# A change to a kernel

A Trainium2 kernel in raw Bass. Each change is traced through the code before it is run; then its result is given, and at the end why.

## The inputs

From the reference program:

~~~python
kernel_name = 'mk_gnn_ffn_d1_gnn_r16_9a5b85'
~~~

The reference program's inputs, by name, type and shape:

~~~text
x: float32 [3125, 256]
src: int32 [103125]
dst: int32 [103125]
L0_gnn_W_in: float32 [256, 256]
L0_gnn_b_in: float32 [256]
L0_gnn_W_out: float32 [256, 256]
L0_gnn_b_out: float32 [256]
L0_ffn_gamma: float32 [256]
L0_ffn_beta: float32 [256]
L0_ffn_Wr: float32 [256, 8]
L0_ffn_br: float32 [8]
L0_ffn_W1: float32 [8, 256, 512]
L0_ffn_b1: float32 [8, 512]
L0_ffn_W2: float32 [8, 512, 256]
L0_ffn_b2: float32 [8, 256]
~~~

## The kernel

This version passes the check below. Parts that the changes do not touch are left out, as marked.

~~~python
from contextlib import ExitStack
import concourse.bass as bass
from concourse import mybir
F32 = mybir.dt.float32
F16 = mybir.dt.float16
I32 = mybir.dt.int32
I16 = mybir.dt.int16
ALU = mybir.AluOpType
ACT = mybir.ActivationFunctionType
AX = mybir.AxisListType
ROUND = 1.5 * 2.0**23
def gnn_ffn(nc, x, src, dst, edges, W_inT, b_in, W_outT, b_out, gamma, beta, Wr, br, W1, b1, W2, b2, out):
    N, D = x.shape
    E = src.shape[0]
    NP = 125
    T = N // NP
# ... lines 17 to 32 left out
    assert N < 2**15 and EC % GRAN == 0
    assert N == NP * T and E % (GRAN * NP) == 0 and (E - SLOTS) % GRAN == 0
    NE, _, H = W1.shape
    HK = H // 128
    TOP = 2
    WP = H // 128
# ... lines 39 to 49 stand in the diff
    EARLY_AT = 2
    XR = 4
    LAG = 3
    HX = 25
    HX_EVERY = 2
    assert N % HX == 0 and T + 1 + HX * HX_EVERY <= 3 * T + 1
    assert FT % FR == 0 and FU < FA - 8
    EU = 5
    PARTS = ((0, (T + 1) // 2), ((T + 1) // 2, T // 2))
    assert EC % EU == 0 and PARTS[0][1] * D <= 7 * 512
# ... lines 60 to 76 left out
    with ExitStack() as ctx:
# ... lines 78 to 82 left out
        REG = 3126
        adj = sb("adj", [128, T * REG], F16)
        v_a = sb("v_a", [128, T * 2 * D], F16)
        v_b = sb("v_b", [128, T * 2 * D], F16)
        ps = ctx.enter_context(nc.psum_tensor("ps", [128, 8, 512], F32))
        def over(buf, at, n, dt, parts=128):
            size = 4 if dt in (F32, I32) else 2
            assert at % size == 0
            v = buf[0:parts, at // 2:at // 2 + n * size // 2]
            return v if dt == F16 else v.bitcast(dt)
        def of_tile(flat, i, u, at, n):
            dt, size = flat.dtype, 2 if flat.dtype == F16 else 4
            tiles = flat.bitcast(mybir.dt.uint8).rearrange("p (i u b) -> p i u b", i=T // WIN, u=WIN)
# ... lines 96 to 113 left out
        at = (T - WIN) * T * NP * 2
        x_flat = over(adj, at, T * D, F32, NP)
        x_all = x_flat.rearrange("p (t f) -> p t f", t=T)
        at = 0
        def take(n, dt, parts=128):
            nonlocal at
            v = over(adj, at, n, dt, parts)
            at += (n * (4 if dt in (F32, I32) else 2) + 3) // 4 * 4
            return v
# ... lines 123 to 125 left out
        at = (WIN * T * NP * 2 + 3) // 4 * 4
# ... lines 127 to 129 left out
        at = digits_at
# ... lines 131 to 137 left out
        at = end
# ... lines 139 to 171 left out
        at = 0
# ... lines 173 to 183 left out
        XW = 2 * D
# ... lines 185 to 201 left out
        def b2_part(part):
            at = XW // 2 + EW
            return ex32[:, part, at:at + D].rearrange("p a w -> p (a w)")
        def taker(buf):
            used = [0]
            def take(n, dt, parts=128):
                v = over(buf, used[0], n, dt, parts)
                used[0] += (n * (4 if dt in (F32, I32) else 2) + 3) // 4 * 4
                assert used[0] <= (T * REG * 2 if buf is adj else T * 2 * D * 2), used
                return v
            return take
# ... lines 213 to 219 stand in the diff
        lg = fa(T * NE, F32, NP).rearrange("p (t e) -> p t e", t=T)
        stats2 = fa(6, F32, NP)
        mv_t = fa(2, F32, NP)
        mv2 = fa(2 * T, F32, NP).rearrange("p (t s) -> p t s", s=2)
        ve2, sd2, rt2 = (fa(WIN, F32, NP) for _ in range(3))
        ve3, sd3, rt3 = (fa(1, F32, NP) for _ in range(3))
        rr = fa(T, F32, NP)
        gb_max = fa(2, F32)
        gb_sq = fa(2, F32)
        xn_sq = fa(2, F32)
        xs_scale = fa(2, F32)
        pow_i = fa(NE, I32)
        pow_j = fa(NE, I32)
# ... lines 233 to 239 stand in the diff
        w_top1, w_top2 = fa(T, F32, NP), fa(T, F32, NP)
# ... lines 241 to 247 stand in the diff
        xs_f = fa(WIN * 2 * D, F16)
        xs_r = [xs_f[0:NP, j * 2 * D:(j + 1) * 2 * D] for j in range(WIN)]
        def in_part(part):
            used = [(part * REG + XW) * 2]
            def take(n, dt, parts=128):
                v = over(adj, used[0], n, dt, parts)
                used[0] += (n * (4 if dt in (F32, I32) else 2) + 3) // 4 * 4
                assert used[0] <= (part + 1) * REG * 2, (part, used[0] - (part + 1) * REG * 2)
# ... lines 256 to 281 stand in the diff
        xT16 = [fc(2 * D, F16).rearrange("k (b s) -> k b s", b=2 * DK) for _ in range(XR)]
        h_g = [fc(H, F32) for _ in range(2)]
        h_hi = [fc(H, F16).rearrange("h (b s) -> h b s", b=HK) for _ in range(FR)]
        h_lo = [fc(H, F16).rearrange("h (b s) -> h b s", b=HK) for _ in range(FR)]
        planes_b = fc(GB * CB * PB, F16, NP).rearrange("p (n y c) -> p n y c", y=PB, c=CB)
        at_y = ((T - 1) * REG + XW) * 2
        y_sb = [over(adj, at_y + r * D * 4, D, F32) for r in range(FR)]
        assert XW + 2 * WIN * D <= REG
        Y_PARTS = ((19, 20, 21, 22, 23), (0, 1, 2, 3, 5))
        y_in = [[over(adj, (Y_PARTS[k][i] * REG + XW) * 2, WIN * D, F32, NP).rearrange("p (t f) -> p t f", t=WIN) for k in range(TOP)]
# ... lines 292 to 311 left out
        S = {n: sem(n) for n in names}
# ... lines 313 to 320 left out
        yc_in = [[sem(f"y{k}_in{i}") for i in range(NB)] for k in range(TOP)]
# ... lines 322 to 326 left out
        DIGITS_AT, KEYS_AT, FIRST_AT, DEGREES_AT = 3, 3, 5, 4
        ROOTS = ((0, 2 * WIN), (2 * WIN, T))
# ... lines 329 to 334 stand in the diff
            w = (u - d) % WIN
            group = i + (u - d - w) // WIN
            return PRIOR[w][0] * group + PRIOR[w][1]
        def need(eng, s, value):
            if not (isinstance(value, int) and value <= 0):
                eng.wait_ge(s, value)
        def loaded(table, most):
            def load(j, eng):
                _, values = nc.values_load_multi_w_load_instructions(
# ... lines 344 to 392 left out
        def step_groups(eng, s, t0, t1, tiles):
            first, end = t0 // WIN, t1 // WIN
            if s > 0:
                loop(eng, first, NE // 2, lambda i: tiles(i, True))
                first = NE // 2
# ... lines 398 to 417 left out
        def _(sp):
# ... lines 419 to 427 left out
            def step(s, t0, t1):
                raw, lo16 = w_spare(step_dest(s))
                if s > 0:
                    sp.wait_ge(S["tile_ps"], s * T)
# ... lines 432 to 435 left out
                def tiles(i, pieces):
                    for u in range(WIN):
# ... lines 438 to 446 left out
                        if pieces and u < WP:
                            sp.wait_ge(S["piece_used"], (s - 1) * NE // 2 * WP + i * WP + (u + 1))
                            piece, shape, b = w_half(s, i, u)
                            to = raw[u % 2]
                            sp.dma_start(to if b == 1 else to.rearrange(shape, b=b), piece).then_inc(piece_in[u % 2], 16)
# ... lines 452 to 485 left out
            def body(i, u, has):
# ... lines 487 to 495 left out
                if has_unit(i, u):
                    e, layer = (u - 1) // 2, (u - 1) % 2
                    part = bass.ds(WIN * i - WIN + PARTS_W[e][layer], 1)
                    if u == 1:
                        sp.wait_ge(S["tile_ps"], LAST + 5 * i)
                        for k in range(2):
                            row = b2[bass.ds(2 * i - 2 + k, 1), :].broadcast_to([128, D])
                            sp.dma_start(b2_part(bass.ds(WIN * i - WIN + PARTS_W[k][0], 1)), row).then_inc(S["b2_in"], 16)
# ... lines 504 to 527 left out
        def _(pool):
# ... lines 529 to 535 left out
            g.iota(iota_x, [[1, 128], [0, SL]], base=0, channel_multiplier=0,
                   allow_small_or_imprecise_dtypes=True).then_inc(S["iotas"], 1)
# ... lines 538 to 544 left out
            def sums(n, done):
# ... lines 546 to 548 left out
                pool.wait_ge(S["hx_ok"], done + 16)
                g.dma_start(hx_dram[part, :], x[part, :], max_dma_last_dim=8192, accum_op=ALU.add).then_inc(S["hx_ok"], 16)
                pool.wait_ge(S["hx_ok"], done + 32)
                g.dma_start(hx_dram[part, :], bass.AP(b_out.tensor, 0, [[0, rows], [1, D]]), accum_op=ALU.add).then_inc(S["hx_ok"], 16)
                pool.wait_ge(S["hx_ok"], done + 48)
            for slot in range(3):
                pool.wait_ge(h_out[slot], H_OUT[slot])
            for n in range(HX):
                pool.wait_ge(S["tile_ps"], T + 1 + n * HX_EVERY)
# ... lines 558 to 597 left out
                    sums(n, 48 * (HX + n))
                pool.wait_ge(S["hx_ok"], 96 * HX)
            pool.wait_ge(S["term_ok"], 1)
# ... lines 601 to 607 stand in the diff
            g.iota(p_plus1, [[0, 1]], base=1, channel_multiplier=1, allow_small_or_imprecise_dtypes=True).then_inc(S["bo_mat"], 1)
# ... lines 609 to 626 stand in the diff
                    pool.wait_ge(S["b1_top_ok"], 1)
                    g.partition_all_reduce(b1_all, b1_top, 128, bass.bass_isa.ReduceOp.max).then_inc(S["b1_all_ok"], 1)
            def add_beta(w, slot):
# ... lines 630 to 632 left out
            for r in range(WIN):
                pool.wait_ge(xs_out[r], 16 * (TA // WIN))
            pool.wait_ge(S["idx_ok"], 1)
# ... lines 636 to 664 left out
            pool.wait_ge(S["idx_ok"], 2)
# ... lines 666 to 672 left out
        def _(act):
# ... lines 674 to 682 left out
            def roots(k):
                t0, t1 = ROOTS[k]
                act.wait_ge(S["stats_ok"], k + 1)
                a.activation(rstd[0:NP, t0:t1], ve[0:NP, t0:t1], ACT.Sqrt).then_inc(S["std_ok"], 1)
# ... lines 687 to 710 left out
            def window(r, i, u, slot=None):
# ... lines 712 to 714 left out
                row = bass.ds(r, 1) if not isinstance(r, int) else slice(r, r + 1)
# ... lines 716 to 734 left out
            def high(n0, s, i, u, bank):
                n = n0 + WIN * i + u
                act.wait_ge(S["tile_ps"], n + 1)
# ... lines 738 to 759 left out
            def step(n0, s, t0, t1):
                raw, _ = w_spare(step_dest(s))
                def tiles(i, pieces):
# ... lines 763 to 781 left out
            def body(i, u, has):
# ... lines 783 to 792 left out
                if has(0):
                    act.wait_ge(S["tile_ps"], n + 1)
# ... lines 795 to 806 left out
            def transposed_rows(w, k, used, bank=None):
                act.wait_ge(S["xnT_ps"], w + 1)
                need(act, S["lg_ps"], used)
                a.activation(xnT[k], ps[:, 3 + k if bank is None else bank, 0:DK * 128].rearrange("k (b p) -> k b p", b=DK)[:, :, 0:NP], ACT.Copy).then_inc(S["xnT_ok"], 1)
            def by_partition(planes, n, tiles, done):
                act.wait_ge(S["rt_by_c"], done + 1)
                by_p = planes[:, n, 0:tiles, :]
                a.activation(by_p, by_p, ACT.Copy, scale=p_plus1[0:NP, 0:1]).then_inc(S["rt_done"], 1)
# ... lines 815 to 830 left out
            def between(j):
                if 1 <= j <= WIN:
                    w = T - WIN - 1 + j
                    transposed_rows(w, tail_twin(w), w - 1, ROWS_BANK)
                if j < WIN - 2:
                    high_rows(T - 3 + j, j + 2, NB - 1)
                if j == 13:
                    by_partition(planes_b, 0, FB, GA)
                    by_partition(planes_b, 1, FB, GA + 1)
                if j == 14:
                    by_partition(planes_b, 2, FB, GA + 2)
                    by_partition(planes_b, 3, FB, GA + 3)
                if j == 15:
                    by_partition(planes_b, 4, FB, GA + 4)
                if j == FA + 4:
                    act.wait_ge(S["ex_in"], 1)
                    a.activation(ex2, m2, ACT.Exp).then_inc(S["ex_ok"], 1)
            def transposed(j):
                act.wait_ge(S["xg_T"], j + 1)
                need(act, S["ffn_h"], j - XR + 1)
                a.activation(xT16[j % XR], ps[:, j % 2, :].bitcast(F16)[:, 0:2 * D].rearrange("k (b s) -> k b s", b=2 * DK),
# ... lines 852 to 855 left out
            for j in range(FT):
                e_next = experts(j + 1, act) if j + 1 < FT and j + 1 != FA else None
# ... lines 858 to 877 left out
        def _(dve):
# ... lines 879 to 886 left out
            for j in range(COARSE):
                v.tensor_scalar(above[:, j, :], iota_g[0:NP, :], key[0:NP, j:j + 1], None, ALU.is_gt).then_inc(S["above_ok"], 1)
            v.tensor_scalar(ident_16, iota_row, iota_col, None, ALU.is_equal)
            v.tensor_scalar(ident, iota_row, iota_col, None, ALU.is_equal).then_inc(S["ident_ok"], 1)
            def statistics(t0, t1):
# ... lines 892 to 899 left out
                v.tensor_scalar(ve[0:NP, t0:t1], mv[0:NP, t0:t1, 1], 1e-5, None, ALU.add).then_inc(S["stats_ok"], 1)
            def roots(k):
                t0, t1 = ROOTS[k]
# ... lines 903 to 930 left out
            def normalise(n):
                t0, m = PAIRS[n]
                need(dve, S["xT_ps"], n - 2)
                for k in range(m):
                    v.tensor_scalar(x_n[n % 3][0:NP, k * D:(k + 1) * D], x_all[:, t0 + k, :], mv[0:NP, t0 + k, 0:1], rstd[0:NP, t0 + k:t0 + k + 1],
                                    ALU.subtract, ALU.mult).then_inc(S["xn_ok"], 1)
            def features(n):
                t, m = PAIRS[n]
                dve.wait_ge(S["hi_act"], n + 1)
                v.scalar_tensor_tensor(va[:, t:t + m, D:2 * D], h_f[n % 3][0:NP, 0:m * D].rearrange("p (t f) -> p t f", t=m), scale[0:NP, 0:1],
                                       va[:, t:t + m, 0:D], ALU.mult, ALU.subtract).then_inc(S["v_ready"], m)
# ... lines 942 to 964 left out
            def one_hots(r, i, u):
# ... lines 966 to 968 left out
                v.tensor_tensor(one_hot_bq[RB[u]], iota_x[:, None, :, :].broadcast_to(pairs),
                                mine[:, :, None, :].broadcast_to(pairs), ALU.is_equal).then_inc(S["oh_ready"], 1)
            def total(n0, s, i, u, bank):
# ... lines 972 to 974 left out
                v.scalar_tensor_tensor(t_hi[0:NP, :], ps[0:NP, bank, D:2 * D], cinv[0:NP, s, bass.ds(t, 1)], t_hi[0:NP, :],
                                       ALU.mult, ALU.add).then_inc(S["psum_read"], 1)
# ... lines 977 to 983 left out
            def result(s, i, u, dest):
# ... lines 985 to 990 left out
                v.tensor_tensor(lo, t_hi[0:NP, :], hi, ALU.subtract).then_inc(S["v_ready"], 1)
# ... lines 992 to 1035 left out
            dve.sem_inc(S["psum_read"], 5)
# ... lines 1037 to 1040 left out
            def early_low(i, u):
                dve.wait_ge(S["early_hi"], WIN * i + u + 1)
                v.tensor_tensor(v_early[RB[u]][:, D:2 * D], t_hi[0:NP, :], v_early[RB[u]][:, 0:D], ALU.subtract).then_inc(S["v_ready"], 1)
# ... lines 1044 to 1072 left out
            def step(s, dest, t0, t1):
                raw, lo16 = w_spare(step_dest(s))
                def tiles(i, pieces):
                    for u in range(WIN):
# ... lines 1077 to 1079 left out
                        if pieces and u < WP:
# ... lines 1081 to 1085 left out
                            else:
                                dve.wait_ge(S["piece_hi"], count - NE * 2 * 2 + 1)
                                v.scalar_tensor_tensor(lo16, raw[u % 2], sw[:, bass.ds((s - 3) * NE + 2 * i + u // 2, 1)],
                                                       w_hi16[:, :], ALU.mult, ALU.subtract).then_inc(S["piece_used"], 1)
# ... lines 1090 to 1105 left out
            with dve.If(fast == 0):
# ... lines 1107 to 1110 left out
                with dve.Fori(0, STEPS) as s:
                    for part, (t0, count) in enumerate(PARTS):
                        with dve.Fori(0, EC // EU) as i:
                            for u in range(EU):
                                dve.wait_ge(S["e_mm"], s * (2 * EC) + i * EU + (part * EC + u + 1))
                                v.tensor_scalar(oh_e[u][:, 0:count, :], node[:, t0:t0 + count, :], dst_e[:, bass.ds(i * EU + u, 1)], None,
                                                ALU.is_equal).then_inc(S["e_oh"], 1)
# ... lines 1118 to 1163 left out
            def logits(w, k, bank=None):
                dve.wait_ge(S["lg_ps"], w + 1)
                v.tensor_tensor(rows(lg, w), ps[0:NP, 5 + k if bank is None else bank, 0:NE], br_bc[0:NP, :], ALU.add).then_inc(S["lg_ok"], 1)
            def tail_logits(w):
                logits(w, tail_twin(w), LOGITS_BANK)
            def first_choice(t0, t1):
                lg_, tmp, hot, e8 = lg[:, t0:t1, :], tmp1[:, t0:t1, :], oh1[:, t0:t1, :], along_tiles(iota_e8, t1 - t0)
                v.tensor_reduce(m1[:, t0:t1], lg_, AX.X, ALU.max)
                v.drain()
                one_hot(hot, lg_, m1[:, t0:t1], n1[:, t0:t1], tmp, e8)
                v.scalar_tensor_tensor(tmp2[:, t0:t1, :], hot, -3e38, lg_, ALU.mult, ALU.add)
                v.drain()
            def second_choice(t0, t1):
                lg_, tmp, hot, e8 = tmp2[:, t0:t1, :], tmp1[:, t0:t1, :], oh2[:, t0:t1, :], along_tiles(iota_e8, t1 - t0)
                v.tensor_reduce(m2[:, t0:t1], lg_, AX.X, ALU.max)
# ... lines 1179 to 1185 stand in the diff
                v.tensor_tensor(tmp, logits_, m[:, :, None].broadcast_to(tmp.shape), ALU.is_equal)
                v.drain()
                v.tensor_tensor(tmp, tmp, e8, ALU.mult)
                v.drain()
                v.tensor_reduce(n, tmp, AX.X, ALU.min)
# ... lines 1191 to 1226 stand in the diff
                v.tensor_scalar(ends_a[:, 1:NE + 1], ends_of(tiles_a), float(FA), None, ALU.min)
                v.drain()
                v.tensor_tensor(k_a, ends_a[:, 1:NE + 1], ends_a[:, 0:NE], ALU.subtract)
                v.tensor_scalar(base_128, ends_a[:, 0:NE], 128.0, None, ALU.mult)
                v.drain()
                v.tensor_scalar(k_128, k_a, 128.0, None, ALU.mult)
                v.drain()
                tmp = tmp1[:, 0:TA, :]
                v.tensor_tensor(tmp, rank[:, 0:TA, :], along_tiles(k_128, TA), ALU.is_ge)
                v.drain()
                v.scalar_tensor_tensor(tmp, tmp, FAR, rank[:, 0:TA, :], ALU.mult, ALU.add)
                v.drain()
                v.tensor_tensor(tmp, tmp, along_tiles(base_128, TA), ALU.add)
                v.drain()
                for k, oh in enumerate((oh1, oh2)):
                    v.tensor_tensor(sum_a[:, 0:TA, :], oh[:, 0:TA, :], tmp, ALU.mult)
# ... lines 1243 to 1253 stand in the diff
                v.tensor_scalar(totals, totals, ROUND, ROUND, ALU.add, ALU.subtract)
                v.drain()
                v.tensor_tensor(tiles_a, totals, k_a, ALU.subtract)
                v.drain()
                ends = ends_of(tiles_a)
                v.tensor_tensor(totals, ends, totals, ALU.subtract)
                v.drain()
                v.tensor_scalar(base_128, totals, 128.0, 128.0 * FA, ALU.mult, ALU.add)
                v.drain()
                return ends
            def places_b():
# ... lines 1265 to 1271 left out
                first = s_top.rearrange("p (k t) -> p k t", k=TOP)[:, :, 0:TA]
                v.tensor_tensor(first, first, s_top_a[:, 0:TOP * TA].rearrange("p (k t) -> p k t", k=TOP), ALU.min)
                v.drain()
            def slots(top, tiles):
                n = TOP * tiles
                v.tensor_tensor(s_all[:, 0:tiles], top[:, 0:tiles], top[:, tiles:n], ALU.min)
                v.tensor_tensor(s_all[:, tiles:n], top[:, 0:tiles], top[:, tiles:n], ALU.max)
                v.drain()
                v.tensor_scalar(s_tile[:, 0:n], s_all[:, 0:n], 1.0 / 128, 1.0 / 256 - 0.5, ALU.mult, ALU.add)
                v.drain()
                v.tensor_scalar(s_tile[:, 0:n], s_tile[:, 0:n], ROUND, ROUND, ALU.add, ALU.subtract)
                v.drain()
                v.scalar_tensor_tensor(s_pin[:, 0:n], s_tile[:, 0:n], -128.0, s_all[:, 0:n], ALU.mult, ALU.add)
                v.drain()
# ... lines 1286 to 1297 stand in the diff
                v.tensor_tensor(le_tiles[:, 0:count, :], tile_row[:, 0:count, None].broadcast_to([128, count, NE]),
                                ends[:, None, :].broadcast_to([128, count, NE]), ALU.is_ge)
                v.drain()
                v.tensor_reduce(expert[:, 0:count], le_tiles[:, 0:count, :], AX.X, ALU.add)
                v.drain()
                v.tensor_scalar(expert[:, 0:count], expert[:, 0:count], float(NE - 1), None, ALU.min)
                v.drain()
                v.tensor_copy(exp_of[:, first:first + count], expert[:, 0:count])
                v.tensor_scalar(empty[:, 0:count], expert[:, 0:count], 0.5, -0.25, ALU.mult, ALU.add)
                v.drain()
                v.tensor_scalar(empty[:, 0:count], empty[:, 0:count], ROUND, ROUND, ALU.add, ALU.subtract)
                v.drain()
                v.scalar_tensor_tensor(part_of[:, first:first + count], empty[:, 0:count], 3.0, expert[:, 0:count], ALU.mult, ALU.add)
                v.drain().then_inc(S["tables_ok"], 1)
            def rows_of(table, first, count):
                p_, c_, t_, b_, no = (r[:, 0:count] for r in (tok_p, tok_c, tok_t, dest, empty))
                v.tensor_scalar(p_, table[:, 0:count], -1.0, 0.0, ALU.add, ALU.max)
                v.scalar_tensor_tensor(no, table[:, 0:count], 0.0, spare_row[:, first:first + count], ALU.is_equal, ALU.mult)
                v.tensor_copy(c_, table[:, count:2 * count])
                v.drain()
                v.tensor_scalar(b_, c_, float(T), None, ALU.is_ge)
                v.drain()
                v.scalar_tensor_tensor(t_, b_, -float(T), c_, ALU.mult, ALU.add)
                v.scalar_tensor_tensor(b_, b_, float(N), no, ALU.mult, ALU.add)
                v.drain()
                v.scalar_tensor_tensor(idx_g[:, first:first + count], t_, float(NP), p_, ALU.mult, ALU.add)
                v.scalar_tensor_tensor(p_, p_, float(T), t_, ALU.mult, ALU.add)
                v.drain()
                v.tensor_tensor(idx_s[:, first:first + count], p_, b_, ALU.add)
                v.drain().then_inc(S["idx_ok"], 1)
            def low_tile():
                v.tensor_tensor(swap, s_top[:, 0:T], s_all[:, 0:T], ALU.subtract)
                v.tensor_reduce(low_top, s_tile[:, 0:T], AX.X, ALU.max)
                v.drain().then_inc(S["low_in"], 1)
                v.tensor_scalar(swap, swap, 0.0, None, ALU.is_gt)
# ... lines 1333 to 1369 left out
            def low_rows(w, slot):
                dve.wait_ge(S["xhi_ok"], w + 1)
                xs = xs_r[slot]
                v.scalar_tensor_tensor(xs[:, D:2 * D], xn2[slot], xs_scale[0:NP, 0:1], xs[:, 0:D],
                                       ALU.mult, ALU.subtract).then_inc(S["xs_ok"], 1)
            def body(i, u, has):
# ... lines 1376 to 1397 left out
                    normalise2(w, u, rr[:, bass.ds(w, 1)])
                if has(6):
# ... lines 1400 to 1407 stand in the diff
                                           ALU.mult, ALU.add).then_inc(S["psum_read"], 1)
                    v.drain()
# ... lines 1410 to 1413 left out
                    v.scalar_tensor_tensor(x1[:, bass.ds(m, 1), :].rearrange("p a f -> p (a f)"), t_hi[0:NP, :], scale[0:NP, 1:2],
                                           h_ring[0:NP, u % 2, :], ALU.mult, ALU.add).then_inc(S["h_used"], 1)
# ... lines 1416 to 1435 stand in the diff
            v.tensor_copy(rows(mv2, last), mv_t)
            v.tensor_scalar(ve3, mv_t[:, 1:2], 1 + 1e-5, 1e-5 ** 2, ALU.mult, ALU.add)
# ... lines 1438 to 1451 left out
            ends_b = []
            def between(j):
# ... lines 1454 to 1459 left out
                if j == 7:
                    v.drain()
# ... lines 1462 to 1485 stand in the diff
                if j == 16:
                    dve.wait_ge(S["tok_ps"], 2)
                    rows_of(ps[:, 6, 0:PB], FA, FB)
                if j == 18:
                    low_count()
                if j == FA + 8:
# ... lines 1492 to 1494 left out
            def hidden(j, b, e, part):
# ... lines 1496 to 1501 left out
                v.scalar_tensor_tensor(hl, h_g[r], sh[:, bass.ds(e, 1)], hh, ALU.mult, ALU.subtract).then_inc(S["hs_ok"], 1)
# ... lines 1503 to 1521 left out
        def _(pe):
            te = nc.tensor
# ... lines 1524 to 1594 left out
            def group(r):
                for w in range(WIN):
                    n = WIN * (r - 1) + w
                    for u in range(WIN):
                        windows(r, w, u)
                        parts = (0, 0, 0, 8, 16, T) if w == 0 else (0, 5, 10, 15, 20, T)
                        if parts[u] == 0 and parts[u + 1] > 0:
                            if w == 0:
                                pe.wait_ge(S["win_out"], T * r)
                            pe.wait_ge(S["psum_read"], n + 5 if w == 0 else n + 4)
# ... lines 1605 to 1607 left out
                    last.then_inc(S["tile_ps"], 1)
# ... lines 1609 to 1612 left out
            te.matmul(ps[0:1, 7, 0:1], in_windows[0:NP, :], ones_col[0:NP, :], start=True, stop=True).then_inc(S["cover_ps"], 1)
            pe.wait_ge(S["win_out"], NR * T)
            def step(n0, s, source, t0, t1):
                def tiles(i):
                    for u in range(WIN):
                        t = WIN * i + u
                        n = n0 + t
                        pe.wait_ge(S["psum_read"], n + 1)
# ... lines 1621 to 1626 left out
                        last.then_inc(S["tile_ps"], 1)
# ... lines 1628 to 1634 left out
            with pe.If(fast == 0):
                pe.wait_ge(S["psum_read"], LAST + 5)
# ... lines 1637 to 1639 left out
                with pe.Fori(0, STEPS) as s:
                    for part, (t0, count) in enumerate(PARTS):
# ... lines 1642 to 1645 left out
                        with pe.Fori(0, EC // EU) as i:
                            for u in range(EU):
                                pe.wait_ge(S["e_oh"], s * (2 * EC) + i * EU + (part * EC + u + 1))
                                pe.wait_ge(e_gathered[u], s * (32 * EC // EU) + i * 16 + (part * 16 * EC // EU + 16))
                                for t in range(count):
                                    te.matmul(ps[0:NP, t // 2, t % 2 * D:(t % 2 + 1) * D], oh_e[u][:, t, :], rows_e[u], start=False, stop=False)
                                    last = te.matmul(ps[0:NP, 7, t:t + 1], oh_e[u][:, t, :], ones_e, start=False, stop=False)
                                last.then_inc(S["e_mm"], 1)
                        for b, n in banks:
                            last = te.matmul(ps[0:NP, b, 0:n], zeros_e[:, 0:NP], zeros_e[:, 0:n], start=False, stop=True)
# ... lines 1656 to 1668 stand in the diff
                        last = te.matmul(ps[0:NP, RB[u], :], of_tile(adj[0:NP, 0:ADJ], i, u, a * NP, NP),
                                         vb[:, a, :], start=(a == 0), stop=(a == T - 1))
                    last.then_inc(S["tile_ps"], 1)
                if isinstance(i, int) and m == 0:
# ... lines 1673 to 1675 left out
                if has(7):
                    if isinstance(i, int) and m == 7:
                        pe.wait_ge(S["f_const"], 80)
                    logits(m - 7, twin(u, 7), earlier(m, u, 7))
            def transposed_rows(w, slot, k, used, bank=None):
                pe.wait_ge(S["xn2_ok"], w + 1)
                need(pe, S["xnT_ok"], used)
                for b in range(DK):
                    last = te.transpose(ps[:, 3 + k if bank is None else bank, b * 128:b * 128 + NP], xn2[slot][:, b * 128:(b + 1) * 128], ident2[0:NP, 0:NP])
                last.then_inc(S["xnT_ps"], 1)
            def logits(w, k, used, bank=None):
                pe.wait_ge(S["xnT_ok"], w + 1)
                need(pe, S["lg_ok"], used)
                for b in range(DK):
# ... lines 1690 to 1704 stand in the diff
                logits(w, tail_twin(w), w, LOGITS_BANK)
            pe.wait_ge(S["lg_ok"], T - 8)
            tail_rows(T - 6)
            logits(T - 7, tail_twin(T - 7), T - 8, LOGITS_BANK)
            pe.wait_ge(S["psum_read"], LAST + T + 5)
            def between(j):
                if 1 <= j <= 5:
# ... lines 1712 to 1723 stand in the diff
                    positions(6, 0, planes_b, oh_pos_b, (2, 4), False, False, GA)
                if j == 17:
                    positions(6, 0, planes_b, oh_pos_b, (4, 5), False, True, GA).then_inc(S["tok_ps"], 1)
                    pe.wait_ge(S["low_in"], 1)
                    te.transpose(ps[0:1, 7, 320:320 + NP], low_top, ident2[0:NP, 0:NP]).then_inc(S["low_ps"], 1)
            def tables_ready():
                pe.wait_ge(S["tables_ok"], 2)
            pe.wait_ge(S["tables_ok"], 1)
            pe.wait_ge(S["w_in"], 16 * 2 * NE)
            def transposed(j):
# ... lines 1734 to 1737 left out
                for b in range(2 * DK):
                    last = te.transpose(ps[:, r, :].bitcast(F16)[:, b * 128:(b + 1) * 128], x_g[u][:, b * 128:(b + 1) * 128], ident16)
# ... lines 1740 to 1809 left out
        args.append(nc.dram_tensor(name, a.shape, mybir.dt.from_np(a.dtype), kind="ExternalInput").ap())
# ... lines 1811 to 1816 left out
~~~

## The check

Each version is built for the chip and then run in the instruction-level simulator with its race detector on. The run must end, and the outputs must be finite and agree with the reference within bounds. A version can fail by a data race, a semaphore race, a deadlock, NaN or inf, wrong values, a read of memory that it has not written, or a refusal by the build. The simulator fills memory that was never written with NaN and refuses most reads of bytes that still belong to an earlier tile.

## Change 1, to the kernel above

~~~diff
--- before.py
+++ after.py
@@ -39,11 +39,12 @@
     WH = DK * H // 2
     assert DK * H == WP * D and STEPS - 2 == NE // 2 and WP <= WIN - 1 and NE // 2 < WIN and 2 * WH == HK * D
     FT = (TOP * N + NE * 127) // 128
-    TA = 15
+    TA = 13
+    CA = 13
     FA = (TOP * TA * NP - NE * 127 + 127) // 128
     FB = FT - FA
     CB = 10
-    assert T * TOP % CB == 0 and TA * TOP % CB == 0
+    assert T * TOP % CB == 0 and TA * TOP % CA == 0
     FAR = 128.0 * 2048
     FU = 8
     FR = 4
@@ -213,7 +214,7 @@
         fa = taker(v_a)
         ident2 = fa(128, F32)
         ident16 = fa(128, F16)
-        ones2 = fa(128, F32)
+        ones2 = fa(128, F16)
         ga_bc, be_bc = fa(D, F32), fa(D, F32)
         wr_sb = fa(DK * NE, F32).rearrange("k (b e) -> k b e", b=DK)
         br_bc = fa(NE, F32)
@@ -233,7 +234,7 @@
         sh, ih, g1, g2 = (fa(NE, F32) for _ in range(4))
         b1T = fa(NE * HK, F32)
         b1_top, b1_all = fa(NE, F32), fa(NE, F32)
-        tri = fa(NP, F32, NP)
+        half_tri = fa(128, F16, NP)[:, 0:NP]
         iota_e8 = fa(NE, F32, NP)
         tile_row, spare_row = fa(FT, F32), fa(FT, F32)
         p_plus1 = fa(1, F32)
@@ -241,7 +242,8 @@
         idx_g, idx_s = fa(FT, I32), fa(FT, I32)
         exp_of, part_of = fa(FT, I32), fa(FT, I32)
         low_scatters = fa(1, I32, 1)
-        oh1, oh2, tmp1, tmp2, both, rank = (fa(T * NE, F32, NP).rearrange("p (t e) -> p t e", t=T) for _ in range(6))
+        oh1, oh2, tmp1, tmp2, rank = (fa(T * NE, F32, NP).rearrange("p (t e) -> p t e", t=T) for _ in range(5))
+        both = fa(T * NE, F16, NP).rearrange("p (t e) -> p t e", t=T)
         m1, m2, n1, ex2, den, swap, w_a, w_b = (fa(T, F32, NP) for _ in range(8))
         xn2 = [fa(D, F32, NP) for _ in range(WIN)]
         xnT = [fa(DK * NP, F32).rearrange("k (b p) -> k b p", b=DK) for _ in range(2)]
@@ -256,26 +258,28 @@
                 return v
             return take
         p4, p19, p20, p21, p22, p23 = (in_part(part) for part in (4, 19, 20, 21, 22, 23))
-        GA, GB = TOP * TA // CB, TOP * T // CB
+        GA, GB = TOP * TA // CA, TOP * T // CB
         PA, PB = 2 * FA, 2 * FB
-        def by_position(take):
-            return take(128 * CB, F16, NP).rearrange("p (x c) -> p x c", c=CB)
-        oh_pos_a = [by_position(p4), by_position(p4), by_position(p19)]
-        oh_pos_b = oh_pos_a[0:2] + [oh_pos_a[2], over(adj, (19 * REG + XW) * 2 + 256 * CB, 128 * CB, F16, NP).rearrange("p (x c) -> p x c", c=CB),
-                                    by_position(p23)]
-        planes_a = p19(GA * CB * PA, F16, NP).rearrange("p (n y c) -> p n y c", y=PA, c=CB)
-        iota_xc = by_position(p22)
-        sum_a, sum_b = (p20(T * NE, F32, NP).rearrange("p (t e) -> p t e", t=T) for _ in range(2))
+        def by_position(take, c):
+            return take(128 * c, F16, NP).rearrange("p (x c) -> p x c", c=c)
+        a4, a19 = in_part(4), in_part(19)
+        oh_pos_a = [by_position(a4, CA), by_position(a19, CA)]
+        planes_a = a4(GA * CA * PA, F16, NP).rearrange("p (n y c) -> p n y c", y=PA, c=CA)
+        oh_pos_b = [by_position(take, CB) for take in (p4, p4, p19, p19, p23)]
+        iota_xa = by_position(p21, CA)
+        iota_xc = by_position(p22, CB)
+        sum_a = p20(T * NE, F32, NP).rearrange("p (t e) -> p t e", t=T)
         s_top, s_top_a, s_all, s_tile, s_pin = (p20(T * TOP, F32, NP) for _ in range(5))
         pin16, tile16, chunk16 = (p20(T * TOP, F16, NP).rearrange("p (n c) -> p n c", c=CB) for _ in range(3))
-        chunk16_a = p20(TA * TOP, F16, NP).rearrange("p (n c) -> p n c", c=CB)
-        per_p = p20(2 * NE, F32, NP).rearrange("p (a e) -> p a e", a=2)
-        totals, tiles_a, tiles_b, tiles_c, k_a, k_128, base_128 = (p20(NE, F32) for _ in range(7))
+        chunk16_a = p20(TA * TOP, F16, NP).rearrange("p (n c) -> p n c", c=CA)
+        pin16_a, tile16_a = (row.rearrange("p n c -> p (n c)")[:, 0:GA * CA].rearrange("p (n c) -> p n c", c=CA) for row in (pin16, tile16))
+        ones_8 = p20(NE, F32)
+        totals, tiles_a, tiles_b, k_a, k_128, base_128 = (p20(NE, F32) for _ in range(6))
         ends_a = p20(NE + 1, F32)
         low_top = p20(1, F32, NP)
         low_end = p20(1, F32, 1)
         tok_p, tok_c, tok_t, dest, empty, expert = (p21(FB, F32) for _ in range(6))
-        le_tiles = p21(FB * NE, F32).rearrange("p (j e) -> p j e", e=NE)
+        le_tiles = p22(FB * NE, F32).rearrange("p (j e) -> p j e", e=NE)
         fc = taker(v_b)
         assert FU == 8
         x_g = [over(adj, ((9 if u < 4 else 14) * REG + XW) * 2 + u % 4 * 4 * D, 2 * D, F16) for u in range(FU)]
@@ -329,6 +333,7 @@
         PRIOR = [(2, 0), (2, 0), (1, 0), (2, 1), (2, 1)]
         LAST = (STEPS - 1) * T
         ROWS_BANK, LOGITS_BANK = 6, 7
+        POS_BANK, POS_AT = 7, 300
         def ring(d, u):
             return RB[(u - d) % WIN]
         def uses(i, u, d):
@@ -601,7 +606,7 @@
             g.memset(ident2, 0.0)
             g.memset(ident16, 0.0)
             g.memset(ones2, 1.0)
-            g.memset(tri, 1.0)
+            g.memset(half_tri, 0.5)
             g.iota(iota_e8, [[1, NE]], base=-NE, channel_multiplier=0, allow_small_or_imprecise_dtypes=True)
             g.iota(tile_row, [[1, FT]], base=0, channel_multiplier=0, allow_small_or_imprecise_dtypes=True)
             g.iota(spare_row, [[1, FT]], base=TOP * N, channel_multiplier=0, allow_small_or_imprecise_dtypes=True)
@@ -609,18 +614,22 @@
             pool.wait_ge(S["bo_mat"], 1)
             g.affine_select(out=ident2, in_=ident2, compare_op=ALU.not_equal, fill=1.0, base=0, pattern=[[-1, 128]], channel_multiplier=1)
             g.affine_select(out=ident16, in_=ident16, compare_op=ALU.not_equal, fill=1.0, base=0, pattern=[[-1, 128]], channel_multiplier=1)
-            g.affine_select(out=tri, in_=tri, compare_op=ALU.is_gt, fill=0.0, base=0, pattern=[[1, NP]],
+            g.affine_select(out=half_tri, in_=half_tri, compare_op=ALU.is_gt, fill=0.0, base=0, pattern=[[1, NP]],
                             channel_multiplier=-1).then_inc(S["pool_const"], 1)
             pool.wait_ge(S["f_const"], 80)
             def body(i, u, has):
                 m = 5 * i + u
                 if has(5):
                     add_beta(m - 5, u)
+                if isinstance(i, int) and m == T - 4:
+                    pool.wait_ge(S["tile_ps"], LAST + T - 3)
+                    g.iota(iota_xa, [[1, 128], [0, CA]], base=0, channel_multiplier=0, allow_small_or_imprecise_dtypes=True)
+                    g.memset(ones_8, 1.0)
+                    g.iota(chunk16_a.rearrange("p n c -> p (n c)"), [[T, TOP], [1, TA]], base=0, channel_multiplier=0,
+                           allow_small_or_imprecise_dtypes=True).then_inc(S["rt_const"], 1)
                 if isinstance(i, int) and m == T - 3:
                     pool.wait_ge(S["tile_ps"], LAST + T - 2)
                     g.iota(iota_xc, [[1, 128], [0, CB]], base=0, channel_multiplier=0, allow_small_or_imprecise_dtypes=True)
-                    g.iota(chunk16_a.rearrange("p n c -> p (n c)"), [[T, TOP], [1, TA]], base=0, channel_multiplier=0,
-                           allow_small_or_imprecise_dtypes=True)
                     g.iota(chunk16, [[CB, T * TOP // CB], [1, CB]], base=0, channel_multiplier=0,
                            allow_small_or_imprecise_dtypes=True).then_inc(S["rt_const"], 1)
                 if isinstance(i, int) and m == WIN - 1:
@@ -1179,7 +1188,7 @@
                 v.drain()
                 one_hot(hot, lg_, m2[:, t0:t1], n1[:, t0:t1], tmp, e8)
                 v.tensor_tensor(both[:, t0:t1, :], oh1[:, t0:t1, :], hot, ALU.add)
-                v.drain()
+                v.drain().then_inc(S["cnt_in"], 1)
             def along_tiles(row, count):
                 return row[0:NP, None, :].broadcast_to([NP, count, NE])
             def one_hot(out_, logits_, m, n, tmp, e8):
@@ -1191,36 +1200,16 @@
                 v.drain()
                 v.tensor_tensor(out_, e8, n[:, :, None].broadcast_to(tmp.shape), ALU.is_equal)
                 v.drain()
-            def counts(part, t0, t1):
-                v.tensor_reduce(per_p[:, part, :], both[:, t0:t1, :].rearrange("p t e -> p e t"), AX.X, ALU.add).then_inc(S["cnt_in"], 1)
-            def prefix(t0, t1):
-                src_, d = both, 1
-                bufs = [sum_a, sum_b]
-                while d < t1 - t0:
-                    dst_ = bufs[0]
-                    v.tensor_tensor(dst_[:, t0 + d:t1, :], src_[:, t0 + d:t1, :], src_[:, t0:t1 - d, :], ALU.add)
-                    v.tensor_copy(dst_[:, t0:t0 + d, :], src_[:, t0:t0 + d, :])
-                    v.drain()
-                    src_, d = dst_, 2 * d
-                    bufs = bufs[::-1]
-                v.tensor_tensor(rank[:, t0:t1, :], src_[:, t0:t1, :], both[:, t0:t1, :], ALU.subtract)
-                v.drain()
             def ends_of(count):
-                src_, d = count, 1
-                bufs = [tiles_b, tiles_c]
-                while d < NE:
-                    dst_ = bufs[0]
-                    v.tensor_tensor(dst_[:, d:NE], src_[:, d:NE], src_[:, 0:NE - d], ALU.add)
-                    v.tensor_copy(dst_[:, 0:d], src_[:, 0:d])
-                    v.drain()
-                    src_, d = dst_, 2 * d
-                    bufs = bufs[::-1]
-                return src_
+                v.tensor_tensor_scan(tiles_b, ones_8, count, 0.0, ALU.mult, ALU.add)
+                v.drain()
+                return tiles_b
             def place_a():
                 dve.wait_ge(S["cnt_ok"], 1)
                 v.memset(ends_a[:, 0:1], 0.0)
-                v.tensor_tensor(rank[:, 0:TA, :], rank[:, 0:TA, :], along_tiles(ps[:, 7, 0:NE], TA), ALU.add)
-                v.tensor_scalar(totals, ps[:, 7, 8:8 + NE], 1.0 / 128, 1.0 / 256 - 0.5, ALU.mult, ALU.add)
+                dve.wait_ge(S["rt_const"], 1)
+                v.tensor_copy(rank[:, 0:TA, :], ps[0:NP, 7, 0:TA * NE].rearrange("p (t e) -> p t e", e=NE))
+                v.tensor_scalar(totals, ps[:, 7, 256:256 + NE], 1.0 / 128, 1.0 / 256 - 0.5, ALU.mult, ALU.add)
                 v.drain()
                 v.tensor_scalar(tiles_a, totals, ROUND, ROUND, ALU.add, ALU.subtract)
                 v.drain()
@@ -1243,11 +1232,10 @@
                     v.drain()
                     v.tensor_reduce(s_top_a[:, k * TA:(k + 1) * TA], sum_a[:, 0:TA, :], AX.X, ALU.add)
                     v.drain()
-                slots(s_top_a, TA)
             def place_b():
                 dve.wait_ge(S["cnt_ok"], 2)
-                v.tensor_tensor(rank[:, TA:T, :], rank[:, TA:T, :], along_tiles(ps[:, 7, 300:300 + NE], T - TA), ALU.add)
-                v.tensor_scalar(totals, ps[:, 7, 308:308 + NE], 127.0, 1.0 / 128, ALU.add, ALU.mult)
+                v.tensor_copy(rank[:, TA:T, :], ps[0:NP, 7, 0:(T - TA) * NE].rearrange("p (t e) -> p t e", e=NE))
+                v.tensor_scalar(totals, ps[:, 7, 256:256 + NE], 127.0, 1.0 / 128, ALU.add, ALU.mult)
                 v.drain()
                 v.tensor_scalar(totals, totals, 1.0 / 256 - 0.5, None, ALU.add)
                 v.drain()
@@ -1286,12 +1274,12 @@
                 v.tensor_copy(pin16.rearrange("p n c -> p (n c)")[:, 0:n], s_pin[:, 0:n])
                 v.tensor_copy(tile16.rearrange("p n c -> p (n c)")[:, 0:n], s_tile[:, 0:n])
                 v.drain()
-            def one_plane(planes, n, first, count, oh, chunk):
+            def one_plane(planes, n, first, count, oh, iota, tiles, pins, chunk):
                 def along(row, width):
-                    return row[:, n:n + 1, :].broadcast_to([NP, width, CB])
+                    return row[:, n:n + 1, :].broadcast_to([NP, width, row.shape[2]])
                 by_p, by_c = planes[:, n, 0:count, :], planes[:, n, count:2 * count, :]
-                v.tensor_tensor(by_p, iota_xc[:, first:first + count, :], along(tile16, count), ALU.is_equal)
-                v.tensor_tensor(oh, iota_xc, along(pin16, 128), ALU.is_equal)
+                v.tensor_tensor(by_p, iota[:, first:first + count, :], along(tiles, count), ALU.is_equal)
+                v.tensor_tensor(oh, iota, along(pins, 128), ALU.is_equal)
                 v.drain()
                 v.tensor_tensor(by_c, by_p, along(chunk, count), ALU.mult).then_inc(S["rt_by_c"], 1)
             def experts_of(count, ends, first):
@@ -1400,8 +1388,7 @@
                     low_rows(m - 6, (u - 6) % WIN)
                 if isinstance(i, int) and m == T - 1:
                     dve.wait_ge(S["tok_ps"], 1)
-                    rows_of(ps[:, 2, 0:PA], 0, FA)
-                    experts_of(FA, ends_a[:, 1:NE + 1], 0)
+                    rows_of(ps[:, POS_BANK, POS_AT:POS_AT + PA], 0, FA)
                 if has(0):
                     dve.wait_ge(S["hi_ok"], n + 1)
                     v.scalar_tensor_tensor(t_hi[0:NP, :], ps[0:NP, RB[u], D:2 * D], cinv[0:NP, STEPS - 1, bass.ds(m, 1)], t_hi[0:NP, :],
@@ -1416,20 +1403,16 @@
                     v.drain()
                 if isinstance(i, int) and m == WIN - 1:
                     scales()
-                if isinstance(i, int) and m == T - 5:
-                    first_choice(0, TA - 2)
-                if isinstance(i, int) and m == T - 4:
-                    second_choice(0, TA - 2)
-                if isinstance(i, int) and m == T - 3:
-                    first_choice(TA - 2, TA)
-                    second_choice(TA - 2, TA)
-                    counts(0, 0, TA)
-                    prefix(0, TA)
-                if isinstance(i, int) and m == T - 2:
+                if isinstance(i, int) and m == TA + 7:
+                    first_choice(0, TA)
+                    second_choice(0, TA)
+                if isinstance(i, int) and m == TA + 8:
                     place_a()
-                    dve.wait_ge(S["rt_const"], 1)
+                if isinstance(i, int) and m == TA + 9:
+                    slots(s_top_a, TA)
                     for c in range(GA):
-                        one_plane(planes_a, c, 0, FA, oh_pos_a[c], chunk16_a)
+                        one_plane(planes_a, c, 0, FA, oh_pos_a[c], iota_xa, tile16_a, pin16_a, chunk16_a)
+                    experts_of(FA, ends_a[:, 1:NE + 1], 0)
             last_step(dve, body)
             last = T - 1
             statistics2(last)
@@ -1462,24 +1445,21 @@
                     first_choice(TA, T)
                 if j == 8:
                     second_choice(TA, T)
-                    counts(1, TA, T)
-                if j == 9:
                     v.tensor_tensor(m2, m2, m1, ALU.subtract)
                     v.drain().then_inc(S["ex_in"], 1)
-                    prefix(TA, T)
-                if j == 10:
+                if j == 9:
                     ends_b.append(place_b())
                     places_b()
                 if j == 11:
                     slots(s_top, T)
                 if j == 12:
-                    one_plane(planes_b, 0, FA, FB, oh_pos_b[0], chunk16)
-                    one_plane(planes_b, 1, FA, FB, oh_pos_b[1], chunk16)
+                    one_plane(planes_b, 0, FA, FB, oh_pos_b[0], iota_xc, tile16, pin16, chunk16)
+                    one_plane(planes_b, 1, FA, FB, oh_pos_b[1], iota_xc, tile16, pin16, chunk16)
                 if j == 13:
-                    one_plane(planes_b, 2, FA, FB, oh_pos_b[2], chunk16)
-                    one_plane(planes_b, 3, FA, FB, oh_pos_b[3], chunk16)
+                    one_plane(planes_b, 2, FA, FB, oh_pos_b[2], iota_xc, tile16, pin16, chunk16)
+                    one_plane(planes_b, 3, FA, FB, oh_pos_b[3], iota_xc, tile16, pin16, chunk16)
                 if j == 14:
-                    one_plane(planes_b, 4, FA, FB, oh_pos_b[4], chunk16)
+                    one_plane(planes_b, 4, FA, FB, oh_pos_b[4], iota_xc, tile16, pin16, chunk16)
                     low_tile()
                 if j == 15:
                     experts_of(FB, ends_b[0], FA)
@@ -1656,13 +1636,32 @@
                         last.then_inc(S["e_acc"], 1)
             pe.wait_ge(S["term_ok"], 1)
             pe.wait_ge(S["psum_read"], LAST + 5)
+            def positions(bank, col, planes, hots, groups, first, ends, done):
+                for n in range(*groups):
+                    pe.wait_ge(S["rt_done"], done + n + 1)
+                    for c in range(hots[n].shape[2]):
+                        last = te.matmul(ps[:, bank, col:col + planes.shape[2]], hots[n][:, :, c], planes[:, n, :, c],
+                                         start=(first and n == groups[0] and c == 0), stop=(ends and n == groups[1] - 1 and c == hots[n].shape[2] - 1))
+                return last
+            def ranks(t0, t1):
+                at = ps[0:NP, 7, 0:(t1 - t0) * NE]
+                te.matmul(at, half_tri, both[:, t0:t1, :].rearrange("p t e -> p (t e)"), start=True, stop=False)
+                for d in range(1, t1):
+                    t = max(d, t0)
+                    te.matmul(at[:, (t - t0) * NE:(t1 - t0) * NE], ones2[0:NP, 0:NP], both[:, t - d:t1 - d, :].rearrange("p t e -> p (t e)"),
+                              start=False, stop=False)
+                te.matmul(at, half_tri, both[:, t0:t1, :].rearrange("p t e -> p (t e)"), start=False, stop=True)
+                for t in range(t1):
+                    last = te.matmul(ps[:, 7, 256:256 + NE], ones2[0:NP, :], both[:, t, :], start=(t == 0), stop=(t == t1 - 1))
+                last.then_inc(S["cnt_ok"], 1)
             def body(i, u, has):
                 m = 5 * i + u
                 n = LAST + m
-                if isinstance(i, int) and m == T - 1:
+                if isinstance(i, int) and m == TA + 9:
                     pe.wait_ge(S["cnt_in"], 1)
-                    te.matmul(ps[0:NP, 7, 0:NE], tri, per_p[:, 0, :], start=True, stop=True)
-                    te.matmul(ps[:, 7, 8:8 + NE], ones2[0:NP, :], per_p[:, 0, :], start=True, stop=True).then_inc(S["cnt_ok"], 1)
+                    ranks(0, TA)
+                if isinstance(i, int) and m == TA + 11:
+                    positions(POS_BANK, POS_AT, planes_a, oh_pos_a, (0, GA), True, True, 0).then_inc(S["tok_ps"], 1)
                 if has(0):
                     pe.wait_ge(S["psum_read"], n + 4)
                     for a in range(T):
@@ -1690,15 +1689,6 @@
                     last = te.matmul(ps[0:NP, 5 + k if bank is None else bank, 0:NE], xnT[k][:, b, :], wr_sb[:, b, :], start=(b == 0), stop=(b == DK - 1))
                 last.then_inc(S["lg_ps"], 1)
             last_step(pe, body)
-            def positions(bank, col, planes, hots, groups, first, ends, done):
-                for n in range(*groups):
-                    pe.wait_ge(S["rt_done"], done + n + 1)
-                    for c in range(CB):
-                        last = te.matmul(ps[:, bank, col:col + planes.shape[2]], hots[n][:, :, c], planes[:, n, :, c],
-                                         start=(first and n == groups[0] and c == 0), stop=(ends and n == groups[1] - 1 and c == CB - 1))
-                return last
-            pe.wait_ge(S["psum_read"], LAST + T + 3)
-            positions(2, 0, planes_a, oh_pos_a, (0, GA), True, True, 0).then_inc(S["tok_ps"], 1)
             def tail_rows(w):
                 transposed_rows(w, w % WIN, tail_twin(w), w, ROWS_BANK)
             def tail_logits(w):
@@ -1712,12 +1702,9 @@
                     tail_rows(T - 6 + j)
                 if 2 <= j <= 7:
                     tail_logits(T - 8 + j)
-                if j == 10:
+                if j == 9:
                     pe.wait_ge(S["cnt_in"], 2)
-                    te.matmul(ps[0:NP, 7, 300:300 + NE], tri, per_p[:, 1, :], start=True, stop=False)
-                    te.matmul(ps[0:NP, 7, 300:300 + NE], ones2[0:NP, 0:NP], per_p[:, 0, :], start=False, stop=True)
-                    te.matmul(ps[:, 7, 308:308 + NE], ones2[0:NP, :], per_p[:, 1, :], start=True, stop=False)
-                    te.matmul(ps[:, 7, 308:308 + NE], ones2[0:NP, :], per_p[:, 0, :], start=False, stop=True).then_inc(S["cnt_ok"], 1)
+                    ranks(TA, T)
                 if j == 15:
                     positions(6, 0, planes_b, oh_pos_b, (0, 2), True, False, GA)
                 if j == 16:
~~~

### Trace

1. Hunks, in order.
- Constants: `TA = 13`, `CA = 13`.
- `ones2` becomes F16. `tri` becomes `half_tri` (F16, 0.5). `both` becomes F16.
- Parts 4 and 19 to 22 of `adj` are laid out again: `a4`, `a19`, `iota_xa`, `pin16_a`, `ones_8`; `le_tiles` moves to part 22.
- `POS_BANK, POS_AT = 7, 300`.
- Pool: `half_tri` setup; a block at m = T-4; `rt_const` now raised twice.
- DVE: `cnt_in` moves to the drain of `second_choice`; `counts` and `prefix` go; `ends_of` is a scan; `place_a`, `place_b` and `one_plane` change; `rows_of` reads bank 7; the schedule moves.
- PE: `positions` moves and `ranks` is new. Both run inside the last step, at m = 22 and m = 24; the bank 2 block and its wait go.

2. Sizes. The window lists and `N == NP * T` give T = 25, WIN = 5, N = 3125. `XW + 2 * WIN * D <= REG` fits D = 256, so XW = 512. The 8-column logits and the table widths fit NE = 8. FA = (3250 - 889)//128 = 18, FT = 56, FB = 38, GA = 2, PA = 36, PB = 76. `FU < FA - 8` is 8 < 10. A part holds (3126 - 512)*2 = 5228 bytes. `a4` takes 128*13*2 = 3328 plus 2*13*36*2 = 1872, that is 5200: it fits by 28 bytes. Two `oh_pos_b` take 5120. Part 21 takes 3328 + 6*152 = 4240; part 22 takes 2560 + 1216 = 3776.

3. Are these parts free when written? A part t is read by the last-step matmuls of tile t. Pool waits `LAST + T - 3`, so tile 21 is done before `iota_xa` and `ones_8`; `iota_xc` waits for tile 22. DVE reaches `place_a` (m = 21) after `hi_ok` of tile 21, and `le_tiles` in part 22 at m = 22 after that of tile 22. `oh_pos_b` overlays `oh_pos_a` and `planes_a`, but DVE has passed `tok_ps` 1 at m = 24, after PE's reads. Closed.

4. `ranks(0, 13)`. The two `half_tri` products sum to the strict lower-triangle count of a tile. For d = 1, t = 1..12 receive `both[t-1]`; for d = 12 only t = 12 receives `both[0]`. For `ranks(13, 25)`, d = 1 starts at t = 13 and d = 24 gives t = 24 tile 0. Each tile gets every earlier tile once. The first matmul sets the bits of all 104 (or 96) columns, so later ones add. The totals matmul at column 256 clears bank 7's bits only after the rank group has ended. Small integers and 0.5 are exact in F16. The rank order is now tile by tile, still a bijection per expert. Values hold.

5. `ends_of`: the scan computes 1*state + count, a prefix sum, in SBUF. `ones_8` is written by Pool before `rt_const` 1, which `place_a` waits for before the scan. `pin16_a` and `tile16_a` are flat views of the 26 values that `slots(s_top_a, 13)` writes. Closed.

6. Does `iota_xc`, now covered by `rt_const` 2, lack a wait? DVE only waits for 1, and reads it at j = 12. Pool issues it at m = 22, before `add_beta` 18 at m = 23. Each Q7 core takes its instructions in order by the Trainium skill's GPSIMD page, so an increment after the later instruction covers the earlier one. PE's `transposed_rows` waits on `xn2_ok`, and DVE's tail logits wait on PE. If `add_beta` raises `xn2_ok`, the chain orders it; its body is left out. No fault is shown.

7. Cycle at m = 20 to 24? DVE raises `cnt_in` at m = 20; PE waits for it at the top of m = 22, needing no later DVE work; DVE waits `cnt_ok` at the end of m = 21. PE's m = 24 waits `rt_done` 2, from ACT. ACT's `by_partition` calls on `planes_a` are left out; a call after the wait for tile 24's `tile_ps` would close a cycle. Likewise FA fell from 22 to 18, while PE's `tok_ps` 2 stays at j = 17; a transpose of tile 18 issued earlier would need `idx_ok` 2, which needs it. That PE loop is left out. Neither can be settled here.

8. Bank 7. `rows_of(ps[:, POS_BANK, POS_AT:POS_AT + PA], 0, FA)` is read by DVE at m = 24 with three instructions. Earlier the table was in bank 2, and the tail logits used bank 7. What keeps PE's next bank 7 write after these reads? After `last_step` PE does:
`pe.wait_ge(S["lg_ok"], T - 8)`, `tail_rows(T - 6)`, `logits(T - 7, tail_twin(T - 7), T - 8, LOGITS_BANK)`.
The last writes columns 0:8 of bank 7. The wait `psum_read` at `LAST + T + 5` stands after it, so it orders nothing for this write.

9. Does `lg_ok` 17 imply that `rows_of` has read? First choice of rows 0..12 at m = 20 shows that DVE has done logits of row m-8 by then; at m = 24 that is row 16, the seventeenth. The lines after `has(6)` leave little room for it: only four lines stand hidden inside the `x1` block, and the tail of the body is printed. So logits most likely come among the lines before `normalise2`, ahead of `rows_of`. The exact line is left out. `lg_ok` 17 can then be met before the reads.

10. The other waits on that path: `xn2_ok` 20 follows `normalise2` of row 19 and `add_beta(m - 5)`, both ahead of `rows_of`; `xnT_ok` 19 is ACT's copy of row 18. None follows `rows_of` in the printed code. PE's own tile 24 wait, `psum_read` at n + 4, covers only tile 22 by the offset that `LAST + T + 5` implies.

11. Is time enough? After `positions` PE runs 25 matmuls of 512 columns. Then PE needs Pool's beta, ACT's copy of row 18 and a transpose after row 19 is normalised, while DVE has `low_rows` with its `xhi_ok` wait, then the reads. The two may meet. The columns differ (0:8 against 300:336), but the Trainium skill's PSUM page says a TensorE write and a VectorE read of one bank and quadrant collide even at disjoint columns, and that the guard is to be by bank.

12. Other bank 7 users. `place_a` has read before `rt_done`, so `positions` is safe. At j = 9 `cnt_in` 2 follows DVE's reads of all tail logits, so `ranks(13, 25)` is safe. At j = 8 the new `cnt_in` count is 2, from two calls. Closed.

13. Weighing. Layout, counts and values close. Two cycles hang on left-out lines and are not claimed. The printed hazard is the tail logits write against DVE's read of the position table in bank 7, with no wait in the printed code ordering PE after `rows_of`. It is possible rather than certain, since the exact line of the logits is left out. The forecast is a PSUM bank conflict reported as a data race.

Verdict before the run: it fails with a data race (chance of passing: 42 in 100).

### Result

The version failed with a data race.

~~~text
PsumBankConflict: PSUM bank conflict (core 0): PE WRITE(ps) and the earlier DVE READ(ps) both use PSUM bank 7, partitions 0-31, and nothing orders them: the earlier instruction is DVE instruction #1168 and engine PE is only synchronized with DVE instructions through #1164.
Prior Instruction I-9020 : DVE TensorCopy out=[dt.float32@adj_set+33949:[[39075, 128], [1, 18]]] in=[dt.float32@ps_set+3902:[[4096, 128], [1, 18]]] 
Current Instruction I-16199 :  PE Matmult wait:S[lg_ok]>=17 out=[dt.float32@ps_set+3584:[[4096, 125], [1, 8]]] in=[dt.float32@v_a_set+768:[[6400, 128], [1, 8]], dt.float32@v_a_set+4487:[[6400, 128], [1, 125]]] start_tensor_calc=True stop_tensor_calc=False tile_size=(128, 128) tile_position=(0, 0) 
~~~

## Trying a fix

Steps 8 to 10 found it. PE's logits(T - 7) write, columns 0:8 of bank 7, waits for lg_ok 17, and PE is synchronized with DVE only through #1164; TensorCopy #1168 reads columns 318:336, rows_of's c_ copy. idx_ok 1, raised on rows_of's closing drain, covers all three reads.

~~~diff
--- before.py
+++ after.py
@@ -1696,4 +1696,5 @@
             pe.wait_ge(S["lg_ok"], T - 8)
             tail_rows(T - 6)
+            pe.wait_ge(S["idx_ok"], 1)
             logits(T - 7, tail_twin(T - 7), T - 8, LOGITS_BANK)
             pe.wait_ge(S["psum_read"], LAST + T + 5)
~~~

The wait puts every bank 7 logits write of the tail behind rows_of's reads. DVE reaches its drain after tok_ps 1, which PE raised earlier, so the printed lines show no cycle. The second idx_ok increment follows the first on DVE, so it cannot race. The main doubt is FA = 18 beside tok_ps 2 at j = 17: left-out PE lines may want tile 18 too early, a deadlock this fault hid. Chance of passing: 73 in 100.

The patched version deadlocked.

~~~text
DeadlockException: Deadlock detected!
simulate(): machine quiescent with 13 timeline(s) still parked — deadlock:
  Core 0: PL waits for DVE, DVE waits for PE, PE waits for PL.
  The program has branches, so an instruction said to be still to come may never run.
  Core 0: PL is stuck at I-1827 (EventSemaphore, just before kernel.py:649): idx_ok (Sem170) is 1 and must be >= 2. DVE I-9751 (Drain, just after kernel.py:1314) would add 1, but comes 24 instructions after I-9704, where DVE is stuck.
  Core 0: DVE is stuck at I-9704 (EventSemaphore, just before kernel.py:1487): ffn_y (Sem193) is 13 and must be >= 14. PE I-17896 (Matmult, kernel.py:1751) would add 1, but comes 49 instructions after I-17824, where PE is stuck; 42 more instructions would add to it.
[cut]
~~~

### A second try, on top of the first

The bank conflict is gone; the run now shows the deadlock that it hid. Pool waits for idx_ok 2, so tiles from FA on cannot be gathered. DVE raises it in rows_of(ps[:, 6, 0:PB], FA, FB) at j = 16, but is stuck before that on ffn_y 14, tile 13. PE would raise ffn_y 49 instructions after its own wait for Pool, likely the gather of tile 18, two tiles ahead of its loop. TA = 13 cut FA from 22 to 18, while tok_ps 2 stayed at j = 17 in PE and rows_of at 16 in DVE. The second table must be finished by PE's j = 15. Moving the chain keeps TA and the layouts: planes, by_partition, positions, experts_of and rows_of move two places, slots one, the low count with them. The message is cut; PE's loop is left out.

~~~diff
--- before.py
+++ after.py
@@ -844,11 +844,11 @@
                 if j < WIN - 2:
                     high_rows(T - 3 + j, j + 2, NB - 1)
-                if j == 13:
+                if j == 11:
                     by_partition(planes_b, 0, FB, GA)
                     by_partition(planes_b, 1, FB, GA + 1)
-                if j == 14:
+                if j == 12:
                     by_partition(planes_b, 2, FB, GA + 2)
                     by_partition(planes_b, 3, FB, GA + 3)
-                if j == 15:
+                if j == 13:
                     by_partition(planes_b, 4, FB, GA + 4)
                 if j == FA + 4:
@@ -1451,21 +1451,20 @@
                     ends_b.append(place_b())
                     places_b()
-                if j == 11:
+                if j == 10:
                     slots(s_top, T)
-                if j == 12:
                     one_plane(planes_b, 0, FA, FB, oh_pos_b[0], iota_xc, tile16, pin16, chunk16)
                     one_plane(planes_b, 1, FA, FB, oh_pos_b[1], iota_xc, tile16, pin16, chunk16)
-                if j == 13:
+                if j == 11:
                     one_plane(planes_b, 2, FA, FB, oh_pos_b[2], iota_xc, tile16, pin16, chunk16)
                     one_plane(planes_b, 3, FA, FB, oh_pos_b[3], iota_xc, tile16, pin16, chunk16)
-                if j == 14:
+                if j == 12:
                     one_plane(planes_b, 4, FA, FB, oh_pos_b[4], iota_xc, tile16, pin16, chunk16)
                     low_tile()
-                if j == 15:
+                if j == 13:
                     experts_of(FB, ends_b[0], FA)
-                if j == 16:
+                if j == 14:
                     dve.wait_ge(S["tok_ps"], 2)
                     rows_of(ps[:, 6, 0:PB], FA, FB)
-                if j == 18:
+                if j == 15:
                     low_count()
                 if j == FA + 8:
@@ -1707,9 +1706,9 @@
                     pe.wait_ge(S["cnt_in"], 2)
                     ranks(TA, T)
+                if j == 13:
+                    positions(6, 0, planes_b, oh_pos_b, (0, 2), True, False, GA)
+                if j == 14:
+                    positions(6, 0, planes_b, oh_pos_b, (2, 4), False, False, GA)
                 if j == 15:
-                    positions(6, 0, planes_b, oh_pos_b, (0, 2), True, False, GA)
-                if j == 16:
-                    positions(6, 0, planes_b, oh_pos_b, (2, 4), False, False, GA)
-                if j == 17:
                     positions(6, 0, planes_b, oh_pos_b, (4, 5), False, True, GA).then_inc(S["tok_ps"], 1)
                     pe.wait_ge(S["low_in"], 1)
~~~

DVE, ACT and PE keep their order and distances in the plane chain, so tok_ps 2 and idx_ok 2 should come before PE wants tile 18. Counts and space do not change. The risk is in the left-out loops: bank 6 or part of adj may have another user near j = 13, or PE may look further ahead than inferred. Those doubts weigh against an otherwise closed chain. Chance of passing: 66 in 100.

The patched version passed the check.

The run bears out the added wait and the earlier chain in the simulator; the patched version was not run on a chip. Together the patches cure both faults, keeping `TA = 13`; the wait gives up overlap of PE's row 18 logits with `rows_of`. The two-tile lookahead was a guess at left-out lines, and no hunk of the second try was tested alone. "the low count with them" is inexact: `low_count()` moved three places, from 18 to 15.

## Why change 1 failed

The rule for the first fault comes from the Trainium skill's PSUM page: TensorE and VectorE are to be kept apart by bank and quadrant, not by address. Before the change the position table stood in bank 2, and `rt_done` before `tok_ps` kept PE behind `place_a`'s bank 7 reads.

The second fault is a matter of schedule: a table must be finished on every engine before the first iteration that asks for a tile it lists, counted with the lookahead. With FA at 22 the first such tile came four later, so `tok_ps` 2 at j = 17 was early enough.

A chip is exposed to the first fault too: such a read and write at once collide even at disjoint columns, with wrong data. That overlap on a chip is not run.

The trace in hindsight. The forecast was right. Steps 8 to 11 decided it: bank 7 shared, and no wait after `rows_of`. Step 9 rested on left-out lines for the place of the logits; the message bears it out, since PE's waits reach only #1164. Step 10's claim that no wait follows `rows_of` also stands. Step 7's first doubt is settled: DVE's copy came after `tok_ps` 1, so the m = 24 wait on `rt_done` was met. Its second doubt, `tok_ps` 2 at j = 17, was a real fault, hidden by the first: the first try's run deadlocked on `idx_ok` 2, and the patched version, with the chain moved earlier, passes. Step 6's doubt about `iota_xc` brought no report, though the patched version reads it from j = 10 on.

To carry over. When a change moves a PSUM result into a bank that other matmuls write later, find the semaphore raised after the last read of that result and check that the next matmul into the same bank and quadrant comes after it, by a wait of its own or through a chain of waits, even when the columns are disjoint. When it also shrinks the first part of a split table, check that the second part is finished before the first tile that needs it.
